# A change to a kernel

A Trainium2 kernel in raw Bass. Each change is traced through the code before it is run; then its result is given, and at the end why.

## The inputs

From the reference program:

~~~python
kernel_name = 'mk_adj_preln_d2_adj_r2_6b0c4a'
~~~

The reference program's inputs, by name, type and shape:

~~~text
x: float32 [16, 512, 128]
adj: int32 [16, 512, 512]
L0_gnn_weight: float32 [3, 128, 128]
L0_gnn_w_ih: float32 [384, 128]
L0_gnn_w_hh: float32 [384, 128]
L0_gnn_b_ih: float32 [384]
L0_gnn_b_hh: float32 [384]
L1_gnn_W: float32 [128, 128]
L1_gnn_a: float32 [1, 256]
~~~

## The kernel

This version passes the check below. Parts that the changes do not touch are left out, as marked.

~~~python
from contextlib import ExitStack
import concourse.bass as bass
from concourse import mybir
F32 = mybir.dt.float32
F32R = mybir.dt.float32r
BF16 = mybir.dt.bfloat16
I32 = mybir.dt.int32
ALU = mybir.AluOpType
ACT = mybir.ActivationFunctionType
P = 128
RING = 4
EPS = 1e-5
SLOPE = 0.2
NEG = -2.0 ** 53
def graph_block(nc, x, adj, inner, outer, out):
    B, _, C, D = x.shape
    N = C * P
    LAYERS = 3
    assert D == P and LAYERS == 3 and C == 4
    GA, GB = LAYERS, LAYERS + 1
    ITERATIONS = B + GB
    def on(i, place):
        return not isinstance(i, int) or 0 <= i - place < B
    def through(i, s):
        if isinstance(i, int):
            return sum(on(j, t) for j in range(i + 1) for t in (2, 1, 0) if j < i or t >= s)
        return i * 3 - s
    def before(i, s):
        return through(i, s) - on(i, s) if isinstance(i, int) else i * 3 - s - 1
    def steps_before(i, s):
        return not isinstance(i, int) or before(i, s) > 0
    def gru_done(i):
        return isinstance(i, int) and i == ITERATIONS - 2
    with ExitStack() as ctx:
        def sb(name, shape, dt=F32):
            return ctx.enter_context(nc.sbuf_tensor(name, shape, dt))
        def bank(name):
            return ctx.enter_context(nc.psum_tensor(name, [P, 512], F32))
        def sem(name):
            return ctx.enter_context(nc.semaphore(name))
        ident = sb("ident", [P, P])
        halves = sb("halves", [P, C])
        inner_in = sb("inner_in", [P, (LAYERS + 3) * D])
# ... lines 44 to 56 left out
        neg_ring = sb("neg_ring", [P, RING, C, N], BF16)
# ... lines 58 to 73 left out
        tz = sb("tz", [P, N])
        gn = sb("gn", [P, N])
        rv = sb("rv", [P, N])
        npre = sb("npre", [P, N])
        kept = sb("kept", [P, N])
        fresh = sb("fresh", [P, N])
        x2 = sb("x2", [P, 2, C, D])
        st2 = sb("st2", [P, C, 6])
        mv2 = sb("mv2", [P, C, 2])
        ve2 = sb("ve2", [P, C])
        rstd2 = sb("rstd2", [P, C])
        x2c = sb("x2c", [P, C, D])
        h2n = sb("h2n", [P, C, D])
        h2T = sb("h2T", [P, N])
        hp = sb("hp", [P, 2, C, D + 2])
        g = sb("g", [P, 2, C, N])
        gmax = sb("gmax", [P, 2, C])
        top = sb("top", [P, C])
        ltop = sb("ltop", [P, C])
        nb1 = sb("nb1", [P, 2, C])
        nb2 = sb("nb2", [P, 2, C])
        e1 = sb("e1", [P, 2, N])
        e2 = sb("e2", [P, 2, N])
        prob = sb("prob", [P, C, N])
        psums = sb("psums", [P, 2, C])
        rsum = sb("rsum", [P, 2, C])
        probT = sb("probT", [P, 2, C, P])
        out_sb = sb("out_sb", [P, C, D])
        X, R, Z, HN, IN = (bank(n) for n in ("X", "R", "Z", "HN", "IN"))
        G0, G1, G2 = (bank(n) for n in ("G0", "G1", "G2"))
        inner_loaded, outer_loaded, stored = sem("inner_loaded"), sem("outer_loaded"), sem("stored")
        x_loaded = [sem(f"x_loaded{j}") for j in range(2)]
        adj_loaded = [sem(f"adj_loaded{j}") for j in range(2)]
        ident_zero, consts = sem("ident_zero"), sem("consts")
        bsum_done, bias_done = sem("bsum_done"), sem("bias_done")
        whh_hi_done, whh_lo_done = sem("whh_hi_done"), sem("whh_lo_done")
        wi_made = [sem(f"wi_made{l}") for l in range(LAYERS)]
# ... lines 111 to 127 left out
        g_turned, x2_done, st2_done, mv2_done = (sem(n) for n in ("g_turned", "x2_done", "st2_done", "mv2_done"))
        eps2_done, rstd2_done, x2c_done, h2n_done = (sem(n) for n in ("eps2_done", "rstd2_done", "x2c_done", "h2n_done"))
        h2_turned, h2T_done, fj_mm, hp_mm = (sem(n) for n in ("h2_turned", "h2T_done", "fj_mm", "hp_mm"))
        hp_done, g_done, top_done, ltop_done, nb_done = (sem(n) for n in ("hp_done", "g_done", "top_done", "ltop_done", "nb_done"))
        exp_done, prob_done, prob_turned, probT_done = (sem(n) for n in ("exp_done", "prob_done", "prob_turned", "probT_done"))
        att_mm, rsum_done, out_done = sem("att_mm"), sem("rsum_done"), sem("out_done")
        block = ctx.enter_context(nc.Block())
        @block.sync
        def _(sp):
            sp.sem_inc(stored, 16)
            def load_weights():
                sp.dma_start(outer_in[:], outer).then_inc(outer_loaded, 16)
                sp.dma_start(inner_in[:], inner).then_inc(inner_loaded, 16)
            def load_x(i, k):
                if i >= RING:
                    sp.wait_ge(x2_done, i - GA)
                if i >= 2:
                    sp.wait_ge(x_loaded[i % 2], i // 2 * 16)
                sp.dma_start(x_ring[:, k], x[i]).then_inc(x_loaded[i % 2], 16)
            def load_adjacency(i, k):
                if i >= 2:
                    sp.wait_ge(A_done, i - 1)
                    sp.wait_ge(neg_done, i - 1)
                    sp.wait_ge(adj_loaded[i % 2], i // 2 * 16)
                sp.dma_start(adj_raw[:, k % 2], adj[i]).then_inc(adj_loaded[i % 2], 16)
            def store(j):
                sp.wait_ge(out_done, (j + 1) * C)
                sp.dma_start(out[j], out_sb[:]).then_inc(stored, 16)
            load_x(0, 0)
            load_adjacency(0, 0)
            load_weights()
            for i in range(1, ITERATIONS + 1):
                if on(i, 0):
                    load_x(i, i % RING)
                    load_adjacency(i, i % RING)
                if on(i, GB + 1):
                    store(i - (GB + 1))
            sp.wait_ge(stored, 16 * (B + 1))
        @block.gpsimd
        def _(pool):
            pool.memset(ident[:], 0.0).then_inc(ident_zero, 1)
            pool.memset(halves[:], -0.5)
            pool.wait_ge(ident_zero, 1)
            pool.affine_select(out=ident[:], in_=ident[:], compare_op=ALU.not_equal, fill=1.0, base=0,
                               pattern=[[-1, P]], channel_multiplier=1).then_inc(consts, 1)
            def norm_scale(i, k):
                if on(i, 0):
                    pool.wait_ge(mv1_done, (i + 1) * C)
                    if i > 0:
                        pool.wait_ge(h0_done, i * C)
                    pool.tensor_scalar(ve1[:], mv1[:, :, 1], EPS, 0.25, ALU.add, ALU.mult).then_inc(eps1_done, 1)
                    pool.wait_ge(eps1_done, i + 1)
                    pool.tensor_tensor(rstd1[:], ve1[:], halves[:], ALU.pow).then_inc(rstd1_done, 1)
                    pool.wait_ge(rstd1_done, i + 1)
                    pool.tensor_tensor(mr1[:], mv1[:, :, 0], rstd1[:], ALU.mult).then_inc(mr1_done, 1)
                    pool.wait_ge(mr1_done, i + 1)
                    pool.tensor_scalar(off1[:], mr1[:], -1.0, None, ALU.mult).then_inc(off1_done, 1)
            def natural_low0(i, k):
                if on(i, 0):
                    pool.wait_ge(nat_hi_done[0], i + 1)
                    pool.tensor_tensor(nat_lo[0][:], h0[:], nat_hi[0][:].bitcast(F32),
                                       ALU.subtract).then_inc(nat_lo_done[0], 1)
            def state_low(i, k, s):
                if on(i, max(s - 1, 0)):
                    if s == 0:
                        pool.wait_ge(hT0_done, i + 1)
                    pool.wait_ge(hi_done[s], i + 1 - max(s - 1, 0))
                    pool.tensor_tensor(hT_lo[s][:], hT[s][:], hT_hi[s][:].bitcast(F32), ALU.subtract).then_inc(lo_done[s], 1)
            def centre2(i, k):
                if on(i, GA):
                    pool.wait_ge(mv2_done, (i - (GA - 1)) * C)
                    pool.tensor_tensor(x2c[:], x2[:, k % 2], mv2[:, :, 0:1].broadcast_to([P, C, D]),
                                       ALU.subtract).then_inc(x2c_done, 1)
            def scale2(i, k):
                if on(i, GA):
                    pool.wait_ge(mv2_done, (i - (GA - 1)) * C)
                    pool.tensor_scalar(ve2[:], mv2[:, :, 1], EPS, None, ALU.add).then_inc(eps2_done, 1)
                    pool.wait_ge(eps2_done, i - (GA - 1))
                    pool.tensor_tensor(rstd2[:], ve2[:], halves[:], ALU.pow).then_inc(rstd2_done, 1)
            def normed2(i, k):
                if on(i, GA):
                    pool.wait_ge(x2c_done, i - (GA - 1))
                    pool.wait_ge(rstd2_done, i - (GA - 1))
                    pool.tensor_tensor(h2n[:], x2c[:], rstd2[:].rearrange("p (c o) -> p c o", o=1).broadcast_to([P, C, D]),
                                       ALU.mult).then_inc(h2n_done, 1)
            def full(i):
                natural_low0(i, i % RING)
                scale2(i, i % RING)
                centre2(i, i % RING)
                normed2(i, i % RING)
                norm_scale(i + 1, (i + 1) % RING)
                state_low(i, i % RING, 1)
# ... lines 220 to 251 left out
            normed2(16, 0)
            state_low(16, 0, 2)
            centre2(17, 1)
            scale2(17, 1)
            normed2(17, 1)
            scale2(18, 2)
            centre2(18, 2)
            normed2(18, 2)
        @block.scalar
        def _(act):
            def wi_high(l):
                act.wait_ge(wi_made[l], 1)
                act.activation(wi_hi[:, l], (G0, G1, G2)[l][:, 0:3 * D], ACT.Identity, scale=0.5).then_inc(wi_hi_done[l], 1)
            def normed(i, k):
                if on(i, 0):
                    act.wait_ge(off1_done, i + 1)
                    for c in range(C):
                        act.activation(h0[:, c], x_ring[:, k, c], ACT.Relu, bias=off1[:, c:c + 1],
                                       scale=rstd1[:, c:c + 1]).then_inc(h0_done, 1)
            def natural_high0(i, k):
                if on(i, 0):
                    act.wait_ge(h0_done, (i + 1) * C)
                    act.copy(nat_hi[0][:], h0[:]).then_inc(nat_hi_done[0], 1)
            def first_state(i, k):
                if on(i, 0):
                    act.wait_ge(turned[0], i + 1)
                    act.copy(hT[0][:], X[:]).then_inc(hT0_done, 1)
            def first_state_high(i, k):
                if on(i, 0):
                    act.wait_ge(turned[0], i + 1)
                    act.copy(hT_hi[0][:], X[:]).then_inc(hi_done[0], 1)
            def state_high(i, k, s):
                if on(i, s - 1):
                    act.wait_ge(h_done, through(i, s - 1))
                    act.copy(hT_hi[s][:], hT[s][:]).then_inc(hi_done[s], 1)
            def natural_high(i, k, s):
                if on(i, 1):
                    act.wait_ge(turned[s], i)
                    act.copy(nat_hi[s][:], X[:]).then_inc(nat_hi_done[s], 1)
            def neighbours_high(i, k, s):
                if on(i, s):
                    act.wait_ge(agg_mm, through(i, s))
                    act.copy(agg_hi[:], X[:]).then_inc(agg_hi_done, 1)
            def own_candidate(i, k, s):
                if on(i, s):
                    act.wait_ge(hn_mm, through(i, s))
                    if steps_before(i, s):
                        act.wait_ge(rv_done, before(i, s))
                    if not steps_before(i, s):
                        act.wait_ge(bias_done, 1)
                    act.activation(hnb[:], HN[:], ACT.Identity, bias=bias[:, 2:3]).then_inc(hnb_done, 1)
            def reset_gate(i, k, s):
                if on(i, s):
                    act.wait_ge(r_mm, through(i, s))
                    if steps_before(i, s):
                        act.wait_ge(rv_done, before(i, s))
                    if not steps_before(i, s):
                        act.wait_ge(bias_done, 1)
                    act.activation(tr[:], R[:], ACT.Tanh, bias=bias[:, 0:1], scale=0.5).then_inc(tr_done, 1)
            def update_gate(i, k, s):
                if on(i, s):
                    act.wait_ge(z_mm, through(i, s))
                    if steps_before(i, s):
                        act.wait_ge(fresh_done, before(i, s))
                    if not steps_before(i, s):
                        act.wait_ge(bias_done, 1)
                    act.activation(tz[:], Z[:], ACT.Tanh, bias=bias[:, 1:2], scale=0.5).then_inc(tz_done, 1)
            def candidate(i, k, s):
                if on(i, s):
                    act.wait_ge(npre_done, through(i, s))
                    if steps_before(i, s):
                        act.wait_ge(h_done, before(i, s))
                    act.activation(gn[:], npre[:], ACT.Tanh, bias=vecs[:, 2:3]).then_inc(gn_done, 1)
            def attention_input(i, k):
                if on(i, GA):
                    act.wait_ge(h2_turned, i - (GA - 1))
                    act.activation(h2T[:], (Z if gru_done(i) else G0)[:], ACT.Relu).then_inc(h2T_done, 1)
            def values(i, k):
                if on(i, GA):
                    act.wait_ge(hp_mm, i - (GA - 1))
                    three_own, last_own = (X, IN) if gru_done(i) else (G1, G2)
                    act.copy(hp[:, k % 2, 0:C - 1], three_own[:, 0:(C - 1) * (D + 2)])
                    act.copy(hp[:, k % 2, C - 1], last_own[:, 0:D + 2]).then_inc(hp_done, 1)
            def exps(i, k, c):
                if on(i, GB):
                    if c == 0:
                        act.wait_ge(nb_done, (i - (GB - 1)) * 2)
                    if c >= 2:
                        act.wait_ge(prob_done, (i - GB) * C + (c - 1))
                    act.activation(e1[:, c % 2], g[:, k % 2, c], ACT.Exp, bias=nb1[:, k % 2, c:c + 1])
                    act.activation(e2[:, c % 2], g[:, k % 2, c], ACT.Exp, bias=nb2[:, k % 2, c:c + 1], scale=SLOPE).then_inc(exp_done, 1)
            def turned_prob(i, k, c):
                if on(i, GB):
                    act.wait_ge(prob_turned, (i - GB) * C + (c + 1))
                    act.copy(probT[:, c % 2], G1[:]).then_inc(probT_done, 1)
            def full(i):
                neighbours_high(i, i % RING, 2)
                own_candidate(i, i % RING, 2)
                normed(i, i % RING)
                state_high(i - 1, (i - 1) % RING, 1)
                natural_high(i, i % RING, 1)
                update_gate(i, i % RING, 2)
                exps(i, i % RING, 0)
                reset_gate(i, i % RING, 2)
                neighbours_high(i, i % RING, 1)
                exps(i, i % RING, 1)
                turned_prob(i, i % RING, 0)
                exps(i, i % RING, 2)
                first_state_high(i, i % RING)
                candidate(i, i % RING, 2)
                turned_prob(i, i % RING, 1)
                first_state(i, i % RING)
                own_candidate(i, i % RING, 1)
                exps(i, i % RING, 3)
                reset_gate(i, i % RING, 1)
                turned_prob(i, i % RING, 2)
                neighbours_high(i, i % RING, 0)
                turned_prob(i, i % RING, 3)
                update_gate(i, i % RING, 1)
                candidate(i, i % RING, 1)
                attention_input(i, i % RING)
                own_candidate(i, i % RING, 0)
                reset_gate(i, i % RING, 0)
                natural_high(i, i % RING, 2)
                state_high(i, i % RING, 2)
                values(i, i % RING)
                update_gate(i, i % RING, 0)
                candidate(i, i % RING, 0)
# ... lines 380 to 560 left out
            exps(18, 2, 3)
            turned_prob(18, 2, 1)
            turned_prob(18, 2, 2)
            exps(19, 3, 0)
            turned_prob(18, 2, 3)
            exps(19, 3, 1)
            turned_prob(19, 3, 0)
            exps(19, 3, 2)
            turned_prob(19, 3, 1)
            exps(19, 3, 3)
            turned_prob(19, 3, 2)
            turned_prob(19, 3, 3)
        @block.vector
        def _(dve):
            def whh_high():
                dve.wait_ge(outer_loaded, 16)
                dve.tensor_scalar(whh_hi[:, 0:2 * D], whhT[:, 0:2 * D], 0.5, None, ALU.mult)
                dve.tensor_scalar(whh_hi[:, 2 * D:], whhT[:, 2 * D:], 0.25, None, ALU.mult).then_inc(whh_hi_done, 1)
            def whh_low():
                dve.wait_ge(whh_hi_done, 1)
                dve.scalar_tensor_tensor(out=whh_lo[:, 0:2 * D], in0=whhT[:, 0:2 * D], scalar=0.5,
                                         in1=whh_hi[:, 0:2 * D].bitcast(F32), op0=ALU.mult, op1=ALU.subtract)
                dve.scalar_tensor_tensor(out=whh_lo[:, 2 * D:], in0=whhT[:, 2 * D:], scalar=0.25,
                                         in1=whh_hi[:, 2 * D:].bitcast(F32), op0=ALU.mult, op1=ALU.subtract).then_inc(whh_lo_done, 1)
            def biases():
                dve.wait_ge(outer_loaded, 16)
                dve.tensor_tensor(bsum[:], vecs[:, 0:3], vecs[:, 3:6], ALU.add).then_inc(bsum_done, 1)
                dve.tensor_scalar(bias[:, 2:3], vecs[:, 5:6], 0.5, None, ALU.mult)
                dve.wait_ge(bsum_done, 1)
                dve.tensor_scalar(bias[:, 0:2], bsum[:, 0:2], 0.5, None, ALU.mult).then_inc(bias_done, 1)
            def wi_low(l):
                dve.wait_ge(wi_hi_done[l], 1)
                dve.scalar_tensor_tensor(out=wi_lo[:, l], in0=(G0, G1, G2)[l][:, 0:3 * D], scalar=0.5, in1=wi_hi[:, l].bitcast(F32),
                                         op0=ALU.mult, op1=ALU.subtract).then_inc(wi_lo_done[l], 1)
            def attention_vectors():
                dve.wait_ge(wa_made, 1)
                dve.tensor_copy(wT[:, D:D + 2], Z[:, 0:2]).then_inc(wa_done, 1)
            def x_stats(i, k):
                if on(i, 0):
                    dve.wait_ge(x_loaded[i % 2], i // 2 * 16 + 16)
                    if i > 0:
                        dve.wait_ge(mv1_done, i * C)
                    for c in range(C):
                        dve.bn_stats(st1[:, c], x_ring[:, k, c]).then_inc(st1_done, 1)
            def x_mean(i, k):
                if on(i, 0):
                    dve.wait_ge(st1_done, (i + 1) * C)
                    if i > 0:
                        dve.wait_ge(mr1_done, i)
                    for c in range(C):
                        dve.bn_aggr(mv1[:, c], st1[:, c]).then_inc(mv1_done, 1)
            def natural_low0(i, k):
                if on(i, 0):
                    dve.wait_ge(nat_hi_done[0], i + 1)
                    dve.tensor_tensor(nat_lo[0][:], h0[:], nat_hi[0][:].bitcast(F32),
                                      ALU.subtract).then_inc(nat_lo_done[0], 1)
            def adjacency(i, k):
                if on(i, 0):
                    dve.wait_ge(adj_loaded[i % 2], i // 2 * 16 + 16)
                    dve.tensor_scalar(A_ring[:, k], adj_raw[:, k % 2], 0.0, None, ALU.not_equal).then_inc(A_done, 1)
            def mask(i, k):
                if on(i, 0):
                    dve.wait_ge(adj_loaded[i % 2], i // 2 * 16 + 16)
                    dve.tensor_scalar(neg_ring[:, k], adj_raw[:, k % 2], 0.0, NEG, ALU.is_le,
                                      ALU.mult).then_inc(neg_done, 1)
            def natural_high0(i, k):
                if on(i, 0):
                    dve.wait_ge(h0_done, (i + 1) * C)
                    dve.tensor_copy(nat_hi[0][:], h0[:]).then_inc(nat_hi_done[0], 1)
            def state_high(i, k, s):
                if on(i, s - 1):
                    dve.wait_ge(h_done, through(i, s - 1))
                    dve.tensor_copy(hT_hi[s][:], hT[s][:]).then_inc(hi_done[s], 1)
            def state_low(i, k, s):
                if on(i, max(s - 1, 0)):
                    if s == 0:
                        dve.wait_ge(hT0_done, i + 1)
                    dve.wait_ge(hi_done[s], i + 1 - max(s - 1, 0))
                    dve.tensor_tensor(hT_lo[s][:], hT[s][:], hT_hi[s][:].bitcast(F32), ALU.subtract).then_inc(lo_done[s], 1)
            def natural_low(i, k, s):
                if on(i, 1):
                    dve.wait_ge(nat_hi_done[s], i)
                    dve.tensor_tensor(nat_lo[s][:], X[:], nat_hi[s][:].bitcast(F32), ALU.subtract).then_inc(nat_lo_done[s], 1)
            def neighbours_low(i, k, s):
                if on(i, s):
                    dve.wait_ge(agg_hi_done, through(i, s))
                    dve.tensor_tensor(agg_lo[:], X[:], agg_hi[:].bitcast(F32), ALU.subtract).then_inc(agg_lo_done, 1)
            def reset(i, k, s):
                if on(i, s):
                    dve.wait_ge(tr_done, through(i, s))
                    dve.wait_ge(hnb_done, through(i, s))
                    if steps_before(i, s):
                        dve.wait_ge(npre_done, before(i, s))
                    dve.scalar_tensor_tensor(out=rv[:], in0=tr[:], scalar=1.0, in1=hnb[:], op0=ALU.add,
                                             op1=ALU.mult).then_inc(rv_done, 1)
            def before_tanh(i, k, s):
                if on(i, s):
                    dve.wait_ge(rv_done, through(i, s))
                    dve.wait_ge(in_mm, through(i, s))
                    if steps_before(i, s):
                        dve.wait_ge(gn_done, before(i, s))
                    dve.tensor_tensor(npre[:], rv[:], IN[:], ALU.add).then_inc(npre_done, 1)
            def keep(i, k, s):
                if on(i, s):
                    dve.wait_ge(tz_done, through(i, s))
                    if steps_before(i, s):
                        dve.wait_ge(h_done, before(i, s))
                    dve.scalar_tensor_tensor(out=kept[:], in0=tz[:], scalar=1.0, in1=hT[s][:], op0=ALU.add,
                                             op1=ALU.mult).then_inc(kept_done, 1)
            def renew(i, k, s):
                if on(i, s):
                    dve.wait_ge(gn_done, through(i, s))
                    dve.wait_ge(tz_done, through(i, s))
                    dve.scalar_tensor_tensor(out=fresh[:], in0=tz[:], scalar=-1.0, in1=gn[:], op0=ALU.add,
                                             op1=ALU.mult).then_inc(fresh_done, 1)
            def new_state(i, k, s):
                if on(i, s):
                    dve.wait_ge(fresh_done, through(i, s))
                    dve.wait_ge(kept_done, through(i, s))
                    if s == LAYERS - 1 and on(i, GA):
                        dve.wait_ge(g_turned, i - (GA - 1))
                    dve.scalar_tensor_tensor(out=hT[s + 1][:], in0=kept[:], scalar=0.5, in1=fresh[:], op0=ALU.mult,
                                             op1=ALU.subtract).then_inc(h_done, 1)
            def residual(i, k):
                if on(i, GA):
                    dve.wait_ge(g_turned, i - (GA - 1))
                    own = R if gru_done(i) else G0
                    if gru_done(i):
                        dve.wait_ge(out_done, (i - GB) * C)
                    dve.scalar_tensor_tensor(out=x2[:, k % 2], in0=own[:].rearrange("p (c d) -> p c d", c=C), scalar=0.5,
                                             in1=x_ring[:, (k + 1) % RING], op0=ALU.mult, op1=ALU.add).then_inc(x2_done, 1)
            def x2_stats(i, k):
                if on(i, GA):
                    dve.wait_ge(x2_done, i - (GA - 1))
                    for c in range(C):
                        dve.bn_stats(st2[:, c], x2[:, k % 2, c]).then_inc(st2_done, 1)
            def x2_mean(i, k):
                if on(i, GA):
                    dve.wait_ge(st2_done, (i - (GA - 1)) * C)
                    for c in range(C):
                        dve.bn_aggr(mv2[:, c], st2[:, c]).then_inc(mv2_done, 1)
            def scores(i, k):
                if on(i, GB):
                    dve.wait_ge(fj_mm, i - (GB - 1))
                    for c in range(C):
                        dve.tensor_tensor_reduce(out=g[:, k % 2, c], in0=G0[:], in1=neg_ring[:, k, c], scale=1.0,
                                                 scalar=-3.0e38, op0=ALU.add, op1=ALU.max,
                                                 accum_out=gmax[:, k % 2, c:c + 1]).then_inc(g_done, 1)
            def offsets(i, k):
                if on(i, GB):
                    dve.wait_ge(g_done, (i - (GB - 1)) * C)
                    dve.wait_ge(hp_done, i - (GB - 1))
                    dve.tensor_tensor(top[:], hp[:, (k + 1) % 2, :, D], gmax[:, k % 2], ALU.add).then_inc(top_done, 1)
                    dve.wait_ge(top_done, i - (GB - 1))
                    dve.scalar_tensor_tensor(out=ltop[:], in0=top[:], scalar=SLOPE, in1=top[:], op0=ALU.mult,
                                             op1=ALU.max).then_inc(ltop_done, 1)
                    dve.wait_ge(ltop_done, i - (GB - 1))
                    dve.tensor_tensor(nb1[:, k % 2], hp[:, (k + 1) % 2, :, D], ltop[:], ALU.subtract).then_inc(nb_done, 1)
                    dve.scalar_tensor_tensor(out=nb2[:, k % 2], in0=hp[:, (k + 1) % 2, :, D], scalar=SLOPE, in1=ltop[:], op0=ALU.mult,
                                             op1=ALU.subtract).then_inc(nb_done, 1)
            def probabilities(i, k, c):
                if on(i, GB):
                    dve.wait_ge(exp_done, (i - GB) * C + (c + 1))
                    dve.scalar_tensor_tensor(out=prob[:, c], in0=e1[:, c % 2], scalar=1.0, in1=e2[:, c % 2],
                                             op0=ALU.mult, op1=ALU.max, accum_out=psums[:, k % 2, c:c + 1]).then_inc(prob_done, 1)
            def output(i, k):
                if on(i, GB):
                    dve.wait_ge(prob_done, (i - (GB - 1)) * C)
                    dve.reciprocal(rsum[:, k % 2], psums[:, k % 2]).then_inc(rsum_done, 1)
                    dve.wait_ge(rsum_done, i - (GB - 1))
                    dve.wait_ge(att_mm, (i - (GB - 1)) * C)
                    dve.wait_ge(stored, (i - (GB - 1)) * 16)
                    for c in range(C):
                        dve.scalar_tensor_tensor(out=out_sb[:, c], in0=G2[:, c * D:(c + 1) * D], scalar=rsum[:, k % 2, c:c + 1],
                                                 in1=x2[:, (k + 1) % 2, c], op0=ALU.mult, op1=ALU.add).then_inc(out_done, 1)
            def full(i):
                new_state(i - 1, (i - 1) % RING, 0)
                neighbours_low(i, i % RING, 2)
                scores(i, i % RING)
                natural_low(i, i % RING, 1)
                offsets(i, i % RING)
                adjacency(i, i % RING)
                probabilities(i, i % RING, 0)
                reset(i, i % RING, 2)
                neighbours_low(i, i % RING, 1)
                probabilities(i, i % RING, 1)
                keep(i, i % RING, 2)
                before_tanh(i, i % RING, 2)
                probabilities(i, i % RING, 2)
                natural_high0(i, i % RING)
                residual(i, i % RING)
                x2_stats(i, i % RING)
                renew(i, i % RING, 2)
                x2_mean(i, i % RING)
                new_state(i, i % RING, 2)
                state_low(i, i % RING, 0)
                probabilities(i, i % RING, 3)
                reset(i, i % RING, 1)
                before_tanh(i, i % RING, 1)
                neighbours_low(i, i % RING, 0)
                x_stats(i + 1, (i + 1) % RING)
                keep(i, i % RING, 1)
                renew(i, i % RING, 1)
                new_state(i, i % RING, 1)
                output(i, i % RING)
                mask(i, i % RING)
                natural_low(i, i % RING, 2)
                x_mean(i + 1, (i + 1) % RING)
                reset(i, i % RING, 0)
                before_tanh(i, i % RING, 0)
                state_low(i, i % RING, 2)
                keep(i, i % RING, 0)
                renew(i, i % RING, 0)
# ... lines 774 to 986 left out
            renew(17, 1, 2)
            new_state(17, 1, 2)
            output(17, 1)
            residual(18, 2)
            x2_stats(18, 2)
            x2_mean(18, 2)
            scores(18, 2)
            offsets(18, 2)
            probabilities(18, 2, 0)
            probabilities(18, 2, 1)
            scores(19, 3)
            probabilities(18, 2, 2)
            probabilities(18, 2, 3)
            offsets(19, 3)
            probabilities(19, 3, 0)
            probabilities(19, 3, 1)
            output(18, 2)
            probabilities(19, 3, 2)
            probabilities(19, 3, 3)
            output(19, 3)
        @block.tensor
        def _(pe):
            def busy():
                pe.wait_ge(consts, 1)
                for _ in range(24):
                    pe.matmul(IN[:, 0:P], ident[:], ident[:], start=True, stop=True)
            def make_wi(l):
                pe.wait_ge(inner_loaded, 16)
                pe.matmul((G0, G1, G2)[l][:, 0:3 * D], wlT[:, l * D:(l + 1) * D], wihT, start=True, stop=True).then_inc(wi_made[l], 1)
            def make_wa():
                pe.wait_ge(outer_loaded, 16)
                pe.matmul(Z[:, 0:2], w_in, vecs[:, 6:8], start=True, stop=True).then_inc(wa_made, 1)
            def three(acc, w_hi, w_lo, v_hi, v_lo, start, stop):
                pe.matmul(acc[:], w_lo, v_hi, start=start, stop=False)
                pe.matmul(acc[:], w_hi, v_lo, start=False, stop=False)
                return pe.matmul(acc[:], w_hi, v_hi, start=False, stop=stop)
            def neighbours(i, k, s):
                if on(i, s):
# ... lines 1025 to 1031 left out
                    for c in range(C):
                        for part in (nat_hi, nat_lo):
                            mm = pe.matmul(X[:], part[s][:, c], A_ring[:, (k - s) % RING, c],
                                           start=(c == 0 and part is nat_hi), stop=(c == C - 1 and part is nat_lo))
                    mm.then_inc(agg_mm, 1)
            def from_state(i, k, s, acc):
                if on(i, s):
                    j, used = (2, hnb_done) if acc is HN else (0, tr_done) if acc is R else (1, tz_done)
                    pe.wait_ge(lo_done[s], i - (s - 1 if s else -1))
                    pe.wait_ge(hi_done[s], i - (s - 1 if s else -1))
                    if not steps_before(i, s):
                        pe.wait_ge(whh_lo_done, 1)
# ... lines 1044 to 1049 left out
                    if acc is HN:
                        mm.then_inc(hn_mm, 1)
            def from_neighbours(i, k, s, acc):
                if on(i, s):
# ... lines 1054 to 1059 left out
                    cols = slice(j * D, (j + 1) * D)
                    three(acc, wi_hi[:, s, cols], wi_lo[:, s, cols], agg_hi[:], agg_lo[:], acc is IN, True).then_inc(done, 1)
            def turn_input(i, k):
                if on(i, 0):
                    pe.wait_ge(h0_done, (i + 1) * C)
                    if through(i, 1) if isinstance(i, int) else True:
                        pe.wait_ge(agg_lo_done, through(i, 1))
                    for c in range(C):
                        mm = pe.transpose(X[:, c * P:(c + 1) * P], h0[:, c], ident[:])
                    mm.then_inc(turned[0], 1)
            def turn_state(i, k, s):
                if on(i, 1):
                    pe.wait_ge(h_done, through(i - 1, 0) if s == 1 else through(i, 1))
                    pe.wait_ge(agg_lo_done, through(i, 2) if s == 1 else through(i, 0))
                    for c in range(C):
                        mm = pe.transpose(X[:, c * P:(c + 1) * P], hT[s][:, c * P:(c + 1) * P], ident[:])
                    mm.then_inc(turned[s], 1)
            def turn_result(i, k):
                if on(i, GA):
# ... lines 1079 to 1082 left out
                    for c in range(C):
                        mm = pe.transpose(own[:, c * D:(c + 1) * D], hT[LAYERS][:, c * P:(c + 1) * P], ident[:])
                    mm.then_inc(g_turned, 1)
            def turn_normed(i, k):
                if on(i, GA):
                    pe.wait_ge(h2n_done, i - (GA - 1))
                    own = Z if gru_done(i) else G0
                    for c in range(C):
                        mm = pe.transpose(own[:, c * P:(c + 1) * P], h2n[:, c], ident[:])
                    mm.then_inc(h2_turned, 1)
            def project(i, k):
                if on(i, GA):
                    if on(i, GB) and not gru_done(i):
                        pe.wait_ge(out_done, (i - (GB - 1)) * C)
                        pe.wait_ge(probT_done, (i - (GB - 1)) * C)
                    pe.wait_ge(h2T_done, i - (GA - 1))
                    three_own, last_own = (X, IN) if gru_done(i) else (G1, G2)
                    for c in range(C):
                        own = three_own[:, c * (D + 2):(c + 1) * (D + 2)] if c < C - 1 else last_own[:, 0:D + 2]
                        mm = pe.matmul(own, h2T[:, c * P:(c + 1) * P], wT, start=True, stop=True)
                    mm.then_inc(hp_mm, 1)
            def neighbour_terms(i, k):
                if on(i, GB):
                    pe.wait_ge(hp_done, i - (GB - 1))
                    for c in range(C):
                        mm = pe.transpose(G0[:, c * P:(c + 1) * P], hp[:, (k + 1) % 2, c, D + 1:D + 2].broadcast_to([P, P]), ident[:])
                    mm.then_inc(fj_mm, 1)
            def turn_prob(i, k, c):
                if on(i, GB):
                    pe.wait_ge(prob_done, (i - GB) * C + (c + 1))
                    if c == 0:
                        pe.wait_ge(hp_done, i - (GB - 1))
                        if gru_done(i - 1):
                            pe.wait_ge(probT_done, (i - GB) * C)
                    else:
                        pe.wait_ge(probT_done, (i - GB) * C + c)
                    for j in range(C):
                        mm = pe.transpose(G1[:, j * P:(j + 1) * P], prob[:, c, j * P:(j + 1) * P], ident[:])
                    mm.then_inc(prob_turned, 1)
            def attend(i, k, c):
                if on(i, GB):
                    pe.wait_ge(probT_done, (i - GB) * C + (c + 1))
                    pe.wait_ge(hp_done, i - (GB - 1))
                    if gru_done(i - 1):
                        pe.wait_ge(out_done, (i - GB) * C)
                    for j in range(C):
                        mm = pe.matmul(G2[:, c * D:(c + 1) * D], probT[:, c % 2, j], hp[:, (k + 1) % 2, j, 0:D],
                                       start=(j == 0), stop=(j == C - 1))
                    mm.then_inc(att_mm, 1)
            def full(i):
                from_state(i - 1, (i - 1) % RING, 0, Z)
                from_neighbours(i - 1, (i - 1) % RING, 0, Z)
                neighbours(i, i % RING, 2)
                neighbour_terms(i, i % RING)
                from_state(i, i % RING, 2, HN)
                from_state(i, i % RING, 2, R)
                from_state(i, i % RING, 2, Z)
                from_neighbours(i, i % RING, 2, R)
                turn_state(i, i % RING, 1)
                from_neighbours(i, i % RING, 2, Z)
                from_neighbours(i, i % RING, 2, IN)
                turn_result(i, i % RING)
                neighbours(i, i % RING, 1)
                from_state(i, i % RING, 1, Z)
                from_state(i, i % RING, 1, R)
                turn_prob(i, i % RING, 0)
                from_state(i, i % RING, 1, HN)
                from_neighbours(i, i % RING, 1, Z)
                turn_prob(i, i % RING, 1)
                turn_input(i, i % RING)
                attend(i, i % RING, 0)
                from_neighbours(i, i % RING, 1, IN)
                from_neighbours(i, i % RING, 1, R)
                turn_prob(i, i % RING, 2)
                attend(i, i % RING, 1)
                neighbours(i, i % RING, 0)
                turn_prob(i, i % RING, 3)
                attend(i, i % RING, 2)
                from_state(i, i % RING, 0, R)
                from_state(i, i % RING, 0, HN)
                turn_normed(i, i % RING)
                attend(i, i % RING, 3)
                from_neighbours(i, i % RING, 0, R)
                turn_state(i, i % RING, 2)
                from_neighbours(i, i % RING, 0, IN)
                project(i, i % RING)
# ... lines 1169 to 1355 left out
INPUTS = ["x", "adj", "L0_gnn_weight", "L0_gnn_w_ih", "L0_gnn_w_hh", "L0_gnn_b_ih", "L0_gnn_b_hh", "L1_gnn_W", "L1_gnn_a"]
def kernel(**inputs):
# ... lines 1358 to 1361 left out
    B, N, D = x.shape
    C = N // P
    def by_partition(v):
        return np.ascontiguousarray(v.reshape(B, C, P, -1).transpose(0, 2, 1, 3))
# ... lines 1366 to 1370 left out
    for name, v in (("x", by_partition(x)), ("adj", by_partition(adj)), ("inner", inner), ("outer", outer)):
        v = np.ascontiguousarray(v)
        arrays[f"in_{name}"] = v
        args.append(nc.dram_tensor(f"in_{name}", v.shape, mybir.dt.from_np(v.dtype), kind="ExternalInput").ap())
    args.append(nc.dram_tensor("out_x", (B, P, C, D), F32, kind="ExternalOutput").ap())
# ... lines 1376 to 1379 left out
~~~

## The check

Each version is built for the chip and then run in the instruction-level simulator with its race detector on. The run must end, and the outputs must be finite and agree with the reference within bounds. A version can fail by a data race, a semaphore race, a deadlock, NaN or inf, wrong values, a read of memory that it has not written, or a refusal by the build. The simulator fills memory that was never written with NaN and refuses most reads of bytes that still belong to an earlier tile.

## Change 1, to the kernel above

~~~diff
--- before.py
+++ after.py
@@ -77,7 +77,7 @@
         npre = sb("npre", [P, N])
         kept = sb("kept", [P, N])
         fresh = sb("fresh", [P, N])
-        x2 = sb("x2", [P, 2, C, D])
+        x2 = sb("x2", [P, 3, C, D])
         st2 = sb("st2", [P, C, 6])
         mv2 = sb("mv2", [P, C, 2])
         ve2 = sb("ve2", [P, C])
@@ -85,7 +85,7 @@
         x2c = sb("x2c", [P, C, D])
         h2n = sb("h2n", [P, C, D])
         h2T = sb("h2T", [P, N])
-        hp = sb("hp", [P, 2, C, D + 2])
+        hp = sb("hp", [P, RING, C, D + 2])
         g = sb("g", [P, 2, C, N])
         gmax = sb("gmax", [P, 2, C])
         top = sb("top", [P, C])
@@ -97,11 +97,12 @@
         prob = sb("prob", [P, C, N])
         psums = sb("psums", [P, 2, C])
         rsum = sb("rsum", [P, 2, C])
-        probT = sb("probT", [P, 2, C, P])
-        out_sb = sb("out_sb", [P, C, D])
+        probT = sb("probT", [P, C, C, P])
+        out_sb = [sb("out_sb", [P, C, D]), inner_in[:, 0:C * D].rearrange("p (c d) -> p c d", c=C)]
         X, R, Z, HN, IN = (bank(n) for n in ("X", "R", "Z", "HN", "IN"))
         G0, G1, G2 = (bank(n) for n in ("G0", "G1", "G2"))
-        inner_loaded, outer_loaded, stored = sem("inner_loaded"), sem("outer_loaded"), sem("stored")
+        inner_loaded, outer_loaded = sem("inner_loaded"), sem("outer_loaded")
+        stored = [sem(f"stored{j}") for j in range(2)]
         x_loaded = [sem(f"x_loaded{j}") for j in range(2)]
         adj_loaded = [sem(f"adj_loaded{j}") for j in range(2)]
         ident_zero, consts = sem("ident_zero"), sem("consts")
@@ -131,10 +132,10 @@
         hp_done, g_done, top_done, ltop_done, nb_done = (sem(n) for n in ("hp_done", "g_done", "top_done", "ltop_done", "nb_done"))
         exp_done, prob_done, prob_turned, probT_done = (sem(n) for n in ("exp_done", "prob_done", "prob_turned", "probT_done"))
         att_mm, rsum_done, out_done = sem("att_mm"), sem("rsum_done"), sem("out_done")
+        last_probT_done = sem("last_probT_done")
         block = ctx.enter_context(nc.Block())
         @block.sync
         def _(sp):
-            sp.sem_inc(stored, 16)
             def load_weights():
                 sp.dma_start(outer_in[:], outer).then_inc(outer_loaded, 16)
                 sp.dma_start(inner_in[:], inner).then_inc(inner_loaded, 16)
@@ -152,7 +153,7 @@
                 sp.dma_start(adj_raw[:, k % 2], adj[i]).then_inc(adj_loaded[i % 2], 16)
             def store(j):
                 sp.wait_ge(out_done, (j + 1) * C)
-                sp.dma_start(out[j], out_sb[:]).then_inc(stored, 16)
+                sp.dma_start(out[j], out_sb[j % 2][:]).then_inc(stored[j % 2], 16)
             load_x(0, 0)
             load_adjacency(0, 0)
             load_weights()
@@ -162,7 +163,8 @@
                     load_adjacency(i, i % RING)
                 if on(i, GB + 1):
                     store(i - (GB + 1))
-            sp.wait_ge(stored, 16 * (B + 1))
+            for j in range(2):
+                sp.wait_ge(stored[j], B // 2 * 16)
         @block.gpsimd
         def _(pool):
             pool.memset(ident[:], 0.0).then_inc(ident_zero, 1)
@@ -194,9 +196,9 @@
                     pool.wait_ge(hi_done[s], i + 1 - max(s - 1, 0))
                     pool.tensor_tensor(hT_lo[s][:], hT[s][:], hT_hi[s][:].bitcast(F32), ALU.subtract).then_inc(lo_done[s], 1)
             def centre2(i, k):
-                if on(i, GA):
+                if on(i, GA) and not gru_done(i):
                     pool.wait_ge(mv2_done, (i - (GA - 1)) * C)
-                    pool.tensor_tensor(x2c[:], x2[:, k % 2], mv2[:, :, 0:1].broadcast_to([P, C, D]),
+                    pool.tensor_tensor(x2c[:], x2[:, i % 3], mv2[:, :, 0:1].broadcast_to([P, C, D]),
                                        ALU.subtract).then_inc(x2c_done, 1)
             def scale2(i, k):
                 if on(i, GA):
@@ -205,7 +207,7 @@
                     pool.wait_ge(eps2_done, i - (GA - 1))
                     pool.tensor_tensor(rstd2[:], ve2[:], halves[:], ALU.pow).then_inc(rstd2_done, 1)
             def normed2(i, k):
-                if on(i, GA):
+                if on(i, GA) and not gru_done(i):
                     pool.wait_ge(x2c_done, i - (GA - 1))
                     pool.wait_ge(rstd2_done, i - (GA - 1))
                     pool.tensor_tensor(h2n[:], x2c[:], rstd2[:].rearrange("p (c o) -> p c o", o=1).broadcast_to([P, C, D]),
@@ -255,8 +257,6 @@
             scale2(17, 1)
             normed2(17, 1)
             scale2(18, 2)
-            centre2(18, 2)
-            normed2(18, 2)
         @block.scalar
         def _(act):
             def wi_high(l):
@@ -330,8 +330,8 @@
                 if on(i, GA):
                     act.wait_ge(hp_mm, i - (GA - 1))
                     three_own, last_own = (X, IN) if gru_done(i) else (G1, G2)
-                    act.copy(hp[:, k % 2, 0:C - 1], three_own[:, 0:(C - 1) * (D + 2)])
-                    act.copy(hp[:, k % 2, C - 1], last_own[:, 0:D + 2]).then_inc(hp_done, 1)
+                    act.copy(hp[:, k, 0:C - 1], three_own[:, 0:(C - 1) * (D + 2)])
+                    act.copy(hp[:, k, C - 1], last_own[:, 0:D + 2]).then_inc(hp_done, 1)
             def exps(i, k, c):
                 if on(i, GB):
                     if c == 0:
@@ -341,9 +341,9 @@
                     act.activation(e1[:, c % 2], g[:, k % 2, c], ACT.Exp, bias=nb1[:, k % 2, c:c + 1])
                     act.activation(e2[:, c % 2], g[:, k % 2, c], ACT.Exp, bias=nb2[:, k % 2, c:c + 1], scale=SLOPE).then_inc(exp_done, 1)
             def turned_prob(i, k, c):
-                if on(i, GB):
+                if on(i, GB) and not gru_done(i - 1):
                     act.wait_ge(prob_turned, (i - GB) * C + (c + 1))
-                    act.copy(probT[:, c % 2], G1[:]).then_inc(probT_done, 1)
+                    act.copy(probT[:, c], G1[:]).then_inc(probT_done, 1)
             def full(i):
                 neighbours_high(i, i % RING, 2)
                 own_candidate(i, i % RING, 2)
@@ -564,12 +564,8 @@
             exps(19, 3, 0)
             turned_prob(18, 2, 3)
             exps(19, 3, 1)
-            turned_prob(19, 3, 0)
             exps(19, 3, 2)
-            turned_prob(19, 3, 1)
             exps(19, 3, 3)
-            turned_prob(19, 3, 2)
-            turned_prob(19, 3, 3)
         @block.vector
         def _(dve):
             def whh_high():
@@ -685,54 +681,64 @@
                 if on(i, GA):
                     dve.wait_ge(g_turned, i - (GA - 1))
                     own = R if gru_done(i) else G0
-                    if gru_done(i):
-                        dve.wait_ge(out_done, (i - GB) * C)
-                    dve.scalar_tensor_tensor(out=x2[:, k % 2], in0=own[:].rearrange("p (c d) -> p c d", c=C), scalar=0.5,
+                    dve.scalar_tensor_tensor(out=x2[:, i % 3], in0=own[:].rearrange("p (c d) -> p c d", c=C), scalar=0.5,
                                              in1=x_ring[:, (k + 1) % RING], op0=ALU.mult, op1=ALU.add).then_inc(x2_done, 1)
             def x2_stats(i, k):
                 if on(i, GA):
                     dve.wait_ge(x2_done, i - (GA - 1))
                     for c in range(C):
-                        dve.bn_stats(st2[:, c], x2[:, k % 2, c]).then_inc(st2_done, 1)
+                        dve.bn_stats(st2[:, c], x2[:, i % 3, c]).then_inc(st2_done, 1)
             def x2_mean(i, k):
                 if on(i, GA):
                     dve.wait_ge(st2_done, (i - (GA - 1)) * C)
                     for c in range(C):
                         dve.bn_aggr(mv2[:, c], st2[:, c]).then_inc(mv2_done, 1)
+            def normed2(i, k):
+                if gru_done(i):
+                    dve.wait_ge(mv2_done, (i - (GA - 1)) * C)
+                    dve.wait_ge(rstd2_done, i - (GA - 1))
+                    for c in range(C):
+                        nd = dve.tensor_scalar(h2n[:, c], x2[:, i % 3, c], mv2[:, c, 0:1], rstd2[:, c:c + 1], ALU.subtract, ALU.mult)
+                    nd.then_inc(h2n_done, 1)
             def scores(i, k):
                 if on(i, GB):
                     dve.wait_ge(fj_mm, i - (GB - 1))
                     for c in range(C):
-                        dve.tensor_tensor_reduce(out=g[:, k % 2, c], in0=G0[:], in1=neg_ring[:, k, c], scale=1.0,
+                        dve.tensor_tensor_reduce(out=g[:, k % 2, c], in0=(HN if gru_done(i - 1) else G0)[:], in1=neg_ring[:, k, c], scale=1.0,
                                                  scalar=-3.0e38, op0=ALU.add, op1=ALU.max,
                                                  accum_out=gmax[:, k % 2, c:c + 1]).then_inc(g_done, 1)
             def offsets(i, k):
                 if on(i, GB):
                     dve.wait_ge(g_done, (i - (GB - 1)) * C)
                     dve.wait_ge(hp_done, i - (GB - 1))
-                    dve.tensor_tensor(top[:], hp[:, (k + 1) % 2, :, D], gmax[:, k % 2], ALU.add).then_inc(top_done, 1)
+                    dve.tensor_tensor(top[:], hp[:, (k + 3) % RING, :, D], gmax[:, k % 2], ALU.add).then_inc(top_done, 1)
                     dve.wait_ge(top_done, i - (GB - 1))
                     dve.scalar_tensor_tensor(out=ltop[:], in0=top[:], scalar=SLOPE, in1=top[:], op0=ALU.mult,
                                              op1=ALU.max).then_inc(ltop_done, 1)
                     dve.wait_ge(ltop_done, i - (GB - 1))
-                    dve.tensor_tensor(nb1[:, k % 2], hp[:, (k + 1) % 2, :, D], ltop[:], ALU.subtract).then_inc(nb_done, 1)
-                    dve.scalar_tensor_tensor(out=nb2[:, k % 2], in0=hp[:, (k + 1) % 2, :, D], scalar=SLOPE, in1=ltop[:], op0=ALU.mult,
+                    dve.tensor_tensor(nb1[:, k % 2], hp[:, (k + 3) % RING, :, D], ltop[:], ALU.subtract).then_inc(nb_done, 1)
+                    dve.scalar_tensor_tensor(out=nb2[:, k % 2], in0=hp[:, (k + 3) % RING, :, D], scalar=SLOPE, in1=ltop[:], op0=ALU.mult,
                                              op1=ALU.subtract).then_inc(nb_done, 1)
             def probabilities(i, k, c):
                 if on(i, GB):
                     dve.wait_ge(exp_done, (i - GB) * C + (c + 1))
                     dve.scalar_tensor_tensor(out=prob[:, c], in0=e1[:, c % 2], scalar=1.0, in1=e2[:, c % 2],
                                              op0=ALU.mult, op1=ALU.max, accum_out=psums[:, k % 2, c:c + 1]).then_inc(prob_done, 1)
+            def turned_prob(i, k, c):
+                if gru_done(i - 1):
+                    dve.wait_ge(prob_turned, (i - GB) * C + (c + 1))
+                    dve.tensor_copy(probT[:, c], (R, Z)[c % 2][:]).then_inc(last_probT_done, 1)
             def output(i, k):
                 if on(i, GB):
                     dve.wait_ge(prob_done, (i - (GB - 1)) * C)
                     dve.reciprocal(rsum[:, k % 2], psums[:, k % 2]).then_inc(rsum_done, 1)
                     dve.wait_ge(rsum_done, i - (GB - 1))
                     dve.wait_ge(att_mm, (i - (GB - 1)) * C)
-                    dve.wait_ge(stored, (i - (GB - 1)) * 16)
-                    for c in range(C):
-                        dve.scalar_tensor_tensor(out=out_sb[:, c], in0=G2[:, c * D:(c + 1) * D], scalar=rsum[:, k % 2, c:c + 1],
-                                                 in1=x2[:, (k + 1) % 2, c], op0=ALU.mult, op1=ALU.add).then_inc(out_done, 1)
+                    if on(i - 2, GB):
+                        dve.wait_ge(stored[i % 2], (i - GB) // 2 * 16)
+                    for c in range(C):
+                        dve.scalar_tensor_tensor(out=out_sb[i % 2][:, c], in0=(IN if gru_done(i - 1) else G2)[:, c * D:(c + 1) * D], scalar=rsum[:, k % 2, c:c + 1],
+                                                 in1=x2[:, (i - 1) % 3, c], op0=ALU.mult, op1=ALU.add).then_inc(out_done, 1)
             def full(i):
                 new_state(i - 1, (i - 1) % RING, 0)
                 neighbours_low(i, i % RING, 2)
@@ -990,6 +996,7 @@
             residual(18, 2)
             x2_stats(18, 2)
             x2_mean(18, 2)
+            normed2(18, 2)
             scores(18, 2)
             offsets(18, 2)
             probabilities(18, 2, 0)
@@ -1001,8 +1008,12 @@
             probabilities(19, 3, 0)
             probabilities(19, 3, 1)
             output(18, 2)
+            turned_prob(19, 3, 0)
             probabilities(19, 3, 2)
+            turned_prob(19, 3, 1)
             probabilities(19, 3, 3)
+            turned_prob(19, 3, 2)
+            turned_prob(19, 3, 3)
             output(19, 3)
         @block.tensor
         def _(pe):
@@ -1105,28 +1116,31 @@
                 if on(i, GB):
                     pe.wait_ge(hp_done, i - (GB - 1))
                     for c in range(C):
-                        mm = pe.transpose(G0[:, c * P:(c + 1) * P], hp[:, (k + 1) % 2, c, D + 1:D + 2].broadcast_to([P, P]), ident[:])
+                        mm = pe.transpose((HN if gru_done(i - 1) else G0)[:, c * P:(c + 1) * P], hp[:, (k + 3) % RING, c, D + 1:D + 2].broadcast_to([P, P]), ident[:])
                     mm.then_inc(fj_mm, 1)
             def turn_prob(i, k, c):
                 if on(i, GB):
                     pe.wait_ge(prob_done, (i - GB) * C + (c + 1))
                     if c == 0:
                         pe.wait_ge(hp_done, i - (GB - 1))
-                        if gru_done(i - 1):
-                            pe.wait_ge(probT_done, (i - GB) * C)
-                    else:
+                    elif not gru_done(i - 1):
                         pe.wait_ge(probT_done, (i - GB) * C + c)
+                    elif c >= 2:
+                        pe.wait_ge(last_probT_done, c - 1)
+                    own = G1 if not gru_done(i - 1) else R if c % 2 == 0 else Z
                     for j in range(C):
-                        mm = pe.transpose(G1[:, j * P:(j + 1) * P], prob[:, c, j * P:(j + 1) * P], ident[:])
+                        mm = pe.transpose(own[:, j * P:(j + 1) * P], prob[:, c, j * P:(j + 1) * P], ident[:])
                     mm.then_inc(prob_turned, 1)
             def attend(i, k, c):
                 if on(i, GB):
-                    pe.wait_ge(probT_done, (i - GB) * C + (c + 1))
+                    if gru_done(i - 1):
+                        pe.wait_ge(last_probT_done, c + 1)
+                    else:
+                        pe.wait_ge(probT_done, (i - GB) * C + (c + 1))
                     pe.wait_ge(hp_done, i - (GB - 1))
-                    if gru_done(i - 1):
-                        pe.wait_ge(out_done, (i - GB) * C)
+                    own = IN if gru_done(i - 1) else G2
                     for j in range(C):
-                        mm = pe.matmul(G2[:, c * D:(c + 1) * D], probT[:, c % 2, j], hp[:, (k + 1) % 2, j, 0:D],
+                        mm = pe.matmul(own[:, c * D:(c + 1) * D], probT[:, c, j], hp[:, (k + 3) % RING, j, 0:D],
                                        start=(j == 0), stop=(j == C - 1))
                     mm.then_inc(att_mm, 1)
             def full(i):
~~~

### Trace

1. The diff, hunk by hunk.
 - `x2` goes to 3 slots (`i % 3`), `hp` to 4 (`k` written, `(k + 3) % RING` read), `probT` to 4 (slot `c`).
 - `out_sb` becomes two buffers, the second a view of `inner_in[:, 0:512]`. `stored` becomes two semaphores, and the initial `sem_inc` goes.
 - `last_probT_done` is new.
 - At i = 18, Pool's `centre2` and `normed2` go, and Vector gets a `normed2` writing `h2n`.
 - At i = 19, Scalar's four `turned_prob` go to Vector, reading R and Z.
 - `residual(18)` loses its `out_done` wait.
 - At i = 19, `neighbour_terms`/`scores` use HN, `turn_prob` uses R/Z and `attend`/`output` use IN.

2. Trip numbers. The tail literals end at 19, with `gru_done(18)`, so ITERATIONS = 20 and B = 16. `x_loaded[i % 2]` indexes a Python list inside functions called by `full`, so `i % 3` and `out_sb[i % 2]` get ordinary integers there too.

3. `x2` slots. `residual(i)` writes `i % 3`, and `output(i)` reads `(i - 1) % 3`, the tile of `residual(i-1)`. Element i-4 matches. `residual(18)` writes slot 0, last filled at 15 and read by `output(16)`. Can the write pass that read without the removed wait? `project(16)` waits `out_done` 13*4 = 52, which is `output(16)` complete. `hp_done`, then `neighbour_terms(17)`, then `scores(17)` (`wait_ge(fj_mm, 14)`) bring that to Vector before `residual(18)`. The removed wait (56) protected the old two-slot overlap with `output(17)`, which now reads slot 1.

4. `hp`. `values(i)` writes slot i%4; iteration i+1 reads (i+1+3)%4 = i%4. i=3 writes 3, and i=4 reads (0+3)%4 = 3. i=18 writes 2, and i=19 reads (3+3)%4 = 2. Slot 2 was last filled at 14 and read in iteration 15; `project(17)` has since waited `out_done` 56 and `probT_done` 56, so `values(18)` cannot overtake those reads. All three kinds of reader (`neighbour_terms`, `offsets`, `attend`) were changed alike.

5. `probT` in steady state. `turned_prob(i,c)` writes slot c, last read by `attend(i-1,c)`. In `full` all `attend(i-1,*)` precede `turn_prob(i,0)`, and the Trainium skill's TensorE page states that matmuls start and complete in program order. `prob_turned` then orders Scalar's write. The tail order on TensorE is left out. The old slots `c % 2` already needed `attend(17,2)` before `turn_prob(18,0)` and `attend(17,3)` before `turn_prob(18,1)`, since Scalar waits only on `prob_turned`; the new need is no stronger.

6. `out_sb`. `output(i)` writes i%2 and `store(j)` reads j%2 with j = i-4: same parity. i = 4, 5 have no wait; neither buffer has an earlier store. i=6 waits `stored[0]` 16 (j=0); i=7 waits `stored[1]` 16 (j=1); i=19 waits 15//2*16 = 112, the seven stores j = 1..13. Store j=2 is issued only after `out_done` 12, hence after `stored[0]` reached 16, so no two stores of one semaphore are in flight together. The final wait is 16//2*16 = 128 on each, eight stores each.

7. The `inner_in` view. Who still reads it at i=5? The printed reader is `make_wi`, with `wlT` and `wihT`; the view definitions are left out. `make_wi` waits `inner_loaded`, increments `wi_made`, and `wi_hi_done` then gates Vector's `wi_low`. Independently, `att_mm` comes from TensorE after those matmuls. The DMA load and the reads are thus finished before Vector's first write at i=5. The view is [P,4,128] F32, like the tensor in slot 0; columns 0..511 lie inside 768.

8. Vector `normed2(18)`. It waits `mv2_done` 15-plus-one groups = 64 and `rstd2_done` 16, the count `scale2(18)` gives. `tensor_scalar` takes two [P,1] F32 scalars, so the same-dtype rule on the Trainium skill's DVE scalar-operand page holds. Can its write of `h2n` meet `turn_normed(17)` still reading? The old Pool writer's only new information was `mv2_done` 64 from this same Vector queue. Whatever ordered it is therefore known to Vector by `x2_mean(18)`. The removed `out_done` wait taught Vector only about its own outputs.

9. `h2n_done` now has two incrementers. Pool makes 15 and Vector the 16th. Could Vector's come before Pool's 15th? `rstd2_done` 16 follows `normed2(17)` on Pool, and the argument of step 8 also places `turn_normed(17)`, which waits for 15, earlier. The last waiter needs 16 and all contributors are ordered. Vector blocks on Pool here, but `scale2(18)` needs only `mv2_done`, already issued: no cycle.

10. HN at 19. `neighbour_terms(19)` waits `hp_done` 16, made by `values(18)` on Scalar after `own_candidate(17,2)`, the last reader of HN. `scores(19)` waits `fj_mm` 16 and reads HN with one SBUF input, so only one PSUM tensor input.

11. R and Z at 19. `turn_prob(19,0)` writes R after `prob_done` 61; Vector issued `residual(18)`, R's reader, before `probabilities(19,0)`, and `mv2_done`/`h2n` wait on it. Z was read by `attention_input(18)`, which precedes `hp_done` 16. c=2 rewrites R after `last_probT_done` 1, c=3 rewrites Z after 2: exactly the copies of c=0 and c=1. Different banks keep Vector and TensorE apart otherwise.

12. IN at 19. `project(18)` wrote IN, `values(18)` read it before `hp_done` 16, and `attend(19)` waits that. Vector's `before_tanh(17,2)` is far earlier. `output(19)` waits `att_mm` 64.

13. `probT` at 19. Vector's `turned_prob(19,0)` follows `output(18)`, which waited `att_mm` 60, so all `attend(18,*)` are done. `attend(19,c)` waits `last_probT_done` c+1. Shapes [P,4,128] against [P,512] match in element count, as in the Scalar copy it replaces.

14. Deadlock at the tail? Vector does `probabilities(19,0)`, `(19,1)`, `output(18)`, then the copies. `output(18)` needs `attend(18,3)`; TensorE's `turn_prob(19,2)` needs the first copy. A cycle through these two waits needs `turn_prob(19,2)` ahead of `attend(18,3)`. The old Scalar copy of (19,1) overwrote slot 1, which `attend(18,3)` reads, gated only by `turn_prob(19,1)`; the passing order therefore has `attend(18,3)` first. Scalar's exps(19,2) and (19,3) need `prob_done` 61 and 62, both before `output(18)`. No cycle.

15. Removed Scalar `turned_prob(19,*)`: their `probT_done` increments 61..64 have no remaining printed waiter; `project` needs at most 56. Space grows 2048 + 4160 + 4096 = 10304 bytes per partition. The total cannot be formed, because allocations are left out.

16. Forecast. No ordering fault or wrong index was met. The riskiest new access is Vector's overwrite of `probT` slots at i=19, closed by `dve.wait_ge(att_mm, ...)` in `output(18)`. The left-out space total and TensorE tail leave some doubt; a pass is expected.

Verdict before the run: it passes the check (chance of passing: 85 in 100).

### Result

The version passed the check.

## Why change 1 passed

A near version failed with a semaphore race:

~~~text
SemaphoreRace: DVE (I-3775) waits for semaphore $102 stored >= 192, which can be met by SP (I-176) (incremented it to 192) and also by SP (I-178) (incremented it to 208): on hardware the wait may pass after either.
~~~

From that version to this one:

~~~diff
--- before.py
+++ after.py
@@ -102,5 +102,6 @@
         X, R, Z, HN, IN = (bank(n) for n in ("X", "R", "Z", "HN", "IN"))
         G0, G1, G2 = (bank(n) for n in ("G0", "G1", "G2"))
-        inner_loaded, outer_loaded, stored = sem("inner_loaded"), sem("outer_loaded"), sem("stored")
+        inner_loaded, outer_loaded = sem("inner_loaded"), sem("outer_loaded")
+        stored = [sem(f"stored{j}") for j in range(2)]
         x_loaded = [sem(f"x_loaded{j}") for j in range(2)]
         adj_loaded = [sem(f"adj_loaded{j}") for j in range(2)]
@@ -136,5 +137,4 @@
         @block.sync
         def _(sp):
-            sp.sem_inc(stored, 16)
             def load_weights():
                 sp.dma_start(outer_in[:], outer).then_inc(outer_loaded, 16)
@@ -154,5 +154,5 @@
             def store(j):
                 sp.wait_ge(out_done, (j + 1) * C)
-                sp.dma_start(out[j], out_sb[j % 2][:]).then_inc(stored, 16)
+                sp.dma_start(out[j], out_sb[j % 2][:]).then_inc(stored[j % 2], 16)
             load_x(0, 0)
             load_adjacency(0, 0)
@@ -164,5 +164,6 @@
                 if on(i, GB + 1):
                     store(i - (GB + 1))
-            sp.wait_ge(stored, 16 * (B + 1))
+            for j in range(2):
+                sp.wait_ge(stored[j], B // 2 * 16)
         @block.gpsimd
         def _(pool):
@@ -734,6 +735,6 @@
                     dve.wait_ge(rsum_done, i - (GB - 1))
                     dve.wait_ge(att_mm, (i - (GB - 1)) * C)
-                    if on(i - 1, GB):
-                        dve.wait_ge(stored, (i - GB) * 16)
+                    if on(i - 2, GB):
+                        dve.wait_ge(stored[i % 2], (i - GB) // 2 * 16)
                     for c in range(C):
                         dve.scalar_tensor_tensor(out=out_sb[i % 2][:, c], in0=(IN if gru_done(i - 1) else G2)[:, c * D:(c + 1) * D], scalar=rsum[:, k % 2, c:c + 1],
~~~

The easiest break was the pair of output buffers. With two buffers, `output(i)` may run while one store is still in flight, so its wait must name one particular store.

In the near version both stores raised one `stored`, which starts at 16. The message's `stored >= 192` is `(i - GB) * 16` at i = 16. Counting from 16, 192 is the value after `store(10)`, which reads the buffer about to be rewritten, and 208 the value after `store(11)`. `store(11)` needs only `out_done` 48, which `output(15)` supplies, so both can be in flight; mapping I-176 and I-178 to these two is likely, as the message names only ids.

The rule comes from the Trainium skill's DMA page: up to 16 engines increment separately, so two DMAs in flight can fill one count together. The message states the same ambiguity. On a chip the near version could overwrite a buffer still being read; not run.

Here `.then_inc(stored[j % 2], 16)` and `dve.wait_ge(stored[i % 2], (i - GB) // 2 * 16)` close it: `store(j)` follows `output(j + 4)`, which has waited for `store(j - 2)`. At i = 16 the wait is 96, the six stores j = 0, 2, ..., 10. The original kernel had one buffer and waited for every earlier store.

The trace in hindsight. The forecast was right. Step 6 decided it: "no two stores of one semaphore are in flight together", with waits of 16, 16 and 112 and a final 128 on each, all of which recount. Step 16 ranks the `probT` overwrite as riskiest, while the near version's run points at the stores that step 6 had closed.

Steps 5, 8 and 14 rest partly on the TensorE tail order, which is left out, and lean on what the passing order must have been. The pass settles those doubts for the simulator, along with the space total that step 15 could not form.

To carry over. When one output buffer becomes two, check whether two stores can be in flight on one semaphore; if so, a wait for the older store alone can be ambiguous. A semaphore per buffer, with the count recomputed for that buffer's stores, can cure it, and so can letting the issuing engine wait for the older store before it issues the younger.
